# A change to a kernel

A Trainium2 kernel in raw Bass. Each change is traced through the code before it is run; then its result is given, and at the end why.

## The inputs

From the reference program:

~~~python
kernel_name = 'mk_prb_d2_jaxref_r8_e7b4b1'
~~~

The reference program's inputs, by name, type and shape:

~~~text
L0_attn_x: float32 [4, 1024, 128]
L0_attn_ln1_w: float32 [128]
L0_attn_ln1_b: float32 [128]
L0_attn_Wqk: float32 [32, 128]
L0_attn_bqk: float32 [32]
L0_attn_Wv: float32 [256, 128]
L0_attn_bv: float32 [256]
L0_attn_Wg: float32 [256, 128]
L0_attn_bg: float32 [256]
L0_attn_Wo: float32 [128, 256]
L0_attn_bo: float32 [128]
L0_attn_ln2_w: float32 [128]
L0_attn_ln2_b: float32 [128]
L0_attn_gamma: float32 [4, 32]
L0_attn_beta: float32 [4, 32]
L0_attn_pos_emb: float32 [65]
L0_ffn_centroids: float32 [64, 128]
L0_ffn_expert_biases: float32 [64]
L0_ffn_Ws_up: float32 [128, 64]
L0_ffn_Ws_down: float32 [64, 128]
L0_ffn_W_up: float32 [64, 128, 64]
L0_ffn_W_down: float32 [64, 64, 128]
L1_attn_Wv: float32 [128, 128]
L1_attn_bv: float32 [128]
L1_attn_Wo: float32 [128, 128]
L1_attn_bo: float32 [128]
L1_ffn_gate_w: float32 [8, 128]
L1_ffn_gate_b: float32 [8]
L1_ffn_w0: float32 [8, 256, 128]
L1_ffn_b0: float32 [8, 256]
L1_ffn_w1: float32 [8, 256, 128]
L1_ffn_b1: float32 [8, 256]
L1_ffn_w2: float32 [8, 128, 256]
L1_ffn_b2: float32 [8, 128]
~~~

## The kernel

This version passes the check below. Parts that the changes do not touch are left out, as marked.

~~~python
from contextlib import ExitStack
import numpy as np
import concourse.bass as bass
from concourse import mybir
ALU = mybir.AluOpType
ACT = mybir.ActivationFunctionType
AX = mybir.AxisListType
F32 = mybir.dt.float32
R32 = mybir.dt.float32r
P = 128
EPS = 1e-5
LOWEST = -3.0e38
CREDIT = 4
def shape_constants(N, QK):
    half = QK // 2
    pos = np.arange(N, dtype=np.float32)
    inv = (np.float32(10000.0) ** (-np.arange(half, dtype=np.float32) / np.float32(half))).astype(np.float32)
    ang = (pos[:, None] * inv[None, :]).astype(np.float32)
    sin, cos = np.sin(ang).astype(np.float32), np.cos(ang).astype(np.float32)
    heads = P // QK
    cos_t = np.tile(np.concatenate([cos, cos], 1).T, (heads, 1))
    sin_t = np.tile(np.concatenate([-sin, sin], 1).T, (heads, 1))
# ... lines 23 to 30 left out
def build_program(nc, a, out):
    B, N, D = a["x"].shape
    T = B * N
    SUB = T // P
    SB = N // P
    TB = 512
    NT = T // TB
    GROUP = 64
    E0 = a["centroids"].shape[1]
    PAIRS = E0 // 2
# ... lines 41 to 43 left out
    HV = a["bv0"].shape[1]
    H1 = HV // P
    U1 = 2 * E1
    HG = 4
    DK = 8
    NG = B * HG
    LAG = 3
    TURN = LAG + 2
    WCH = 4
    MAXIMA = 2 * 4 * HG * (N // TB)
    CARRY = 16
    SLOTS, T1, T0 = MAXIMA + 2, CARRY + 3, CARRY + 35
    PRO, PRO_T0 = MAXIMA - CARRY + 1, 38
    SLOTS_END = CARRY + 1
    OD_W = ("od_half0", "od_half1")
    MR = 3 * HG * DK
    AV0 = 17
    NI = N // 16
    SCALE = 1.0 / float(DK) ** 0.5
    ctx = ExitStack()
    with ctx:
# ... lines 65 to 73 left out
        sem = {n: ctx.enter_context(nc.semaphore("s_" + n)) for n in names}
        base = (nc.sbuf_base + 63) // 64 * 64
        KB = 1024
        place = {}
        def region(name, start, size):
            place[name] = [base + start, base + start + size]
        def sb(where, name, shape, dt=F32):
            at, end = place[where]
            size = 4 * int(np.prod(shape[1:]))
            size = (size + 31) // 32 * 32
            assert at + size <= end, (where, name, at + size - end)
            place[where][0] = at + size
            return nc.alloc_sbuf_tensor_at(name, shape, dt, offset=at)
        region("keep", 0, 54 * KB)
        region("ffn0_lo", 54 * KB, 33 * KB)
        region("ffn0_hi", 87 * KB, 33 * KB)
        region("gates", 120 * KB, 16 * KB)
        region("work", 136 * KB, 71 * KB + 512)
        region("attn0", 87 * KB, 33 * KB)
        region("attn0w", 120 * KB + 16 * KB, 71 * KB + 512)
        region("attn1b", 54 * KB, 48 * KB)
        region("ffn1c", 102 * KB, 2 * KB)
        region("gates1", 104 * KB, 16 * KB)
        region("v_all", 120 * KB, 16 * KB)
        region("ffn1_lo", 136 * KB, 24 * KB)
        region("attn1", 184 * KB, 23 * KB + 512)
        region("ffn1_hi", 160 * KB, 24 * KB)
        region("ffn1w", 184 * KB, 23 * KB + 512)
        region("ffn1v", 120 * KB, 16 * KB)
        region("ffn1x", 54 * KB, 48 * KB)
        region("prep1", 160 * KB, 44 * KB)
        region("prep1w", 204 * KB, 3 * KB + 512)
        X = sb("keep", "X", [P, SUB, D])
        XTH = sb("keep", "XTH", [P, T], R32)
        XTL = sb("keep", "XTL", [P, T], R32)
        IDN = sb("keep", "IDN", [P, P])
        PICK64 = sb("keep", "PICK64", [P, 64], R32)
        PICK8 = sb("keep", "PICK8", [16, 8], R32)
        COLS = sb("keep", "COLS", [P, 16])
        COL1 = sb("keep", "COL1", [P, 2 + 2 * U1])
        ST = sb("keep", "ST", [P, SB, 6])
        MV = sb("keep", "MV", [P, SB, 2])
        VE = sb("keep", "VE", [P, SB])
        SD = sb("keep", "SD", [P, SB])
        RS = sb("keep", "RS", [P, SB])
        STAGE = sb("keep", "STAGE", [P, 64 + 8])
        WUL_RAW = nc.alloc_sbuf_tensor_at("WUL_RAW", [P, E0 * 64 + 64], F32, offset=place["ffn0_lo"][0])
        WUL = sb("ffn0_lo", "WUL", [P, E0 * 64 + 64], R32)
        WDL_RAW = nc.alloc_sbuf_tensor_at("WDL_RAW", [P, UN0, D], F32, offset=place["ffn0_lo"][0])
        WDL = sb("ffn0_lo", "WDL", [P, UN0, D], R32)
        WUH = sb("ffn0_hi", "WUH", [P, E0 * 64 + 64], R32)
        WDH = sb("ffn0_hi", "WDH", [P, UN0, D], R32)
        CWT = sb("gates", "CWT", [P, T], R32)
        SU = [sb("work", f"SU{i}", [P, TB]) for i in range(2)]
        HF = [sb("work", f"HF{i}", [P, TB]) for i in range(3)]
        HH = [sb("work", f"HH{i}", [P, TB], R32) for i in range(3)]
        HL = [sb("work", f"HL{i}", [P, TB], R32) for i in range(3)]
        YF = sb("work", "YF", [P, TB])
        PICKW = sb("work", "PICKW", [P, E0, 64], R32)
        XN = sb("attn0", "XN", [P, SB, D])
        Z = sb("attn0", "Z", [P, SB, D])
        XF = sb("attn0", "XF", [P, N])
        ZF = sb("attn0", "ZF", [P, N])
        ZTH = sb("attn0", "ZTH", [P, N], R32)
        ZTL = sb("attn0", "ZTL", [P, N], R32)
        V = sb("attn0", "V", [P, SB, HV])
        w = "attn0w"
        WZR = nc.alloc_sbuf_tensor_at("WZR", [P, 2 * P + 2 * HV], F32, offset=place[w][0])
        WZL = sb(w, "WZL", [P, 2 * P + 2 * HV], R32)
        WZH = sb(w, "WZH", [P, 2 * P + 2 * HV], R32)
        WO0 = sb(w, "WO0", [P, H1, D])
        CEN = sb(w, "CEN", [P, E0])
        COS = sb(w, "COS", [P, N])
        SIN = sb(w, "SIN", [P, N])
        BVB = sb(w, "BVB", [P, HV])
        BOB = sb(w, "BOB", [P, D])
        L2W = sb(w, "L2W", [P, D])
        L2B = sb(w, "L2B", [P, D])
        EBB = sb(w, "EBB", [P, E0])
        BIAS = sb(w, "BIAS", [P, GROUP])
        SIG = sb(w, "SIG", [P, SB, E0])
        BI = sb(w, "BI", [P, SB, E0])
        CUT = sb(w, "CUT", [P, SB, E0])
        CS = sb(w, "CS", [P, SB, 2 * E0], R32)
        TOP8 = sb(w, "TOP8", [P, SB, 8])
        WS = sb(w, "WS", [P, 3, SB])
        QA = sb(w, "QA", [P, N])
        QB = sb(w, "QB", [P, N])
        G = sb(w, "G", [P, H1, N])
        AT = sb(w, "AT", [P, SB, P])
        TMP = sb(w, "TMP", [P, SB, GROUP])
        LK = sb(w, "LK", [P, SB, 32])
        KV = sb(w, "KV", [P, HV])
        QQ = sb(w, "QQ", [P, N])
        OG = sb(w, "OG", [P, H1, N])
        YT = sb(w, "YT", [P, SB, D])
        XN1 = sb("prep1", "XN1", [P, SB, D])
        XF1 = sb("prep1", "XF1", [P, N])
        XFP = sb("prep1", "XFP", [P, N])
        PF = sb("prep1", "PF", [P, N])
        PH = sb("prep1", "PH", [P, N], R32)
        PL = sb("prep1", "PL", [P, N], R32)
        WV1H = sb("prep1w", "WV1H", [P, D], R32)
        WV1L = sb("prep1w", "WV1L", [P, D], R32)
        WV1 = sb("prep1w", "WV1", [P, D])
        GW = sb("prep1w", "GW", [P, E1])
        GBB = sb("prep1w", "GBB", [P, E1])
        BVB1 = sb("prep1w", "BVB1", [P, D])
        LG = sb("prep1", "LG", [P, SB, 16])
        TOP2 = sb("prep1", "TOP2", [P, SB, 8])
        SEL2 = sb("prep1", "SEL2", [P, SB, 8])
        CUT2 = sb("prep1", "CUT2", [P, SB, 16])
        MASK2 = sb("prep1", "MASK2", [P, SB, E1])
        SH = sb("prep1", "SH", [P, SB, E1])
        EX = sb("prep1", "EX", [P, SB, E1])
        GM = sb("prep1", "GM", [P, SB, E1])
        GSUM = sb("prep1", "GSUM", [P, 2, SB])
        GATE = sb("prep1", "GATE", [P, SB, E1])
        GS = sb("keep", "GS", [P, SUB, 2 * E1], R32)
        V1 = sb("v_all", "V1", [P, NG, SB, HG, DK])
        L = [sb("attn1b", f"L{i}", [P, HG, N], R32) for i in range(2)]
        R = [sb("attn1", f"R{i}", [P, N], R32) for i in range(2)]
        EX1 = [sb("attn1b", f"EX1{i}", [P, 2 * TB]) for i in range(4)]
        VA = [sb("attn1", f"VA{i}", [P, SB, HG, 32]) for i in range(2)]
        MX = [sb("attn1", f"MX{i}", [P, 2, HG, 4, 2]) for i in range(2)]
        MN = [sb("attn1", f"MN{i}", [P, 2, HG * 4]) for i in range(2)]
        MH = [sb("attn1", f"MH{i}", [HG * 4, P], R32) for i in range(2)]
        ML = [sb("attn1", f"ML{i}", [HG * 4, P], R32) for i in range(2)]
        OSB = [sb("attn1", f"OSB{i}", [P, TB]) for i in range(2)]
        ONE = nc.alloc_sbuf_tensor_at("ONE", [P, N], R32, offset=base + 54 * KB + 32 * KB)
        F1 = E1 * 2 * P
        W1R = nc.alloc_sbuf_tensor_at("W1R", [P, 2, F1], F32, offset=place["ffn1_lo"][0])
        W1L = sb("ffn1_lo", "W1L", [P, 2, F1], R32)
        W2R = nc.alloc_sbuf_tensor_at("W2R", [P, U1, D], F32, offset=place["ffn1_lo"][0])
        W2L = sb("ffn1_lo", "W2L", [P, U1, D], R32)
# ... lines 209 to 211 left out
        OT = sb("ffn1v", "OT", [P, 2 * HG, NI])
        DT = sb("ffn1x", "DT", [P, 2 * HG, NI])
        B2R = sb("ffn1c", "B2R", [16, D])
        B2H = sb("ffn1c", "B2H", [16, D], R32)
        B2L = sb("ffn1c", "B2L", [16, D], R32)
        S1 = [sb("ffn1w", f"S1{i}", [P, TB]) for i in range(2)]
        AH = [sb("ffn1w", f"AH{i}", [P, TB]) for i in range(2)]
        HF1 = [sb("ffn1w", f"HF1{i}", [P, TB]) for i in range(2)]
        HH1 = [sb("ffn1v", f"HH1{i}", [P, TB], R32) for i in range(3)]
        HL1 = [sb("ffn1x", f"HL1{i}", [P, TB], R32) for i in range(3)]
        GTT = sb("gates1", "GTT", [16, T], R32)
        REC = sb("ffn1w", "REC", [P, TB])
        ON = sb("ffn1w", "ON", [P, TB])
        Y2 = sb("ffn1w", "Y2", [P, TB])
        FIN = sb("ffn1x", "FIN", [P, 4, D])
        phd = nc.dram_tensor("phd", [NG * 32, N], F32)
        pld = nc.dram_tensor("pld", [NG * 32, N], F32)
        od = nc.dram_tensor("od", [NG * HG, 32, N], F32)
        md = [nc.dram_tensor(f"md{i}", [2, 2, HG, TB], F32) for i in range(2)]
        PA, PB, PC, PD = [ctx.enter_context(nc.psum_tensor(n, [P, 2 * TB], F32)) for n in ("PA", "PB", "PC", "PD")]
        def bank(i):
            t = (PA, PB, PC, PD)[i // 2]
            return t[:, TB * (i % 2):TB * (i % 2) + TB]
        block = ctx.enter_context(nc.Block())
        def before(p, k, units):
            return p - k if p >= k else max(u for u in range(units) if u % k == p) - units
        def wu_cols(c):
            w = PAIRS // WCH * P
            return slice(w * c, w * c + w + (64 if c == WCH - 1 else 0))
        def wd_units(c):
            return slice(PAIRS // WCH * c, PAIRS // WCH * (c + 1))
        def w1_cols(c):
            return slice(U1 // WCH * P * c, U1 // WCH * P * (c + 1))
        def w2_units(c):
            return slice(U1 // WCH * c, U1 // WCH * (c + 1))
        def seq_of(at):
            idx, kind = at
            if kind == "pro":
                return ("turn", 0, 0) if idx == PRO_T0 else ("max", idx - (idx > PRO_T0), 0)
            if idx < CARRY:
                return "max", MAXIMA - CARRY + idx, 0
            if kind == "end" or idx == T1:
                return "turn", 1, 0
            if idx == T0:
                return "turn", 0, 1
            return "max", idx - CARRY - (idx > T1) - (idx > T0), 1
        def slot_bank(at):
            return bank(4 + (at[0] + (0 if at[1] == "pro" else PRO)) % 3)
        def nth(n=0, c=0):
            return n + (c + 1)
        def nth_free(n, c=0):
            return n + (c + 1 + CREDIT)
        def mm3(out, w, x, start, stop):
            nc.tensor.matmul(out, w[0], x[0], start=start, stop=False)
            nc.tensor.matmul(out, w[0], x[1], start=False, stop=False)
            return nc.tensor.matmul(out, w[1], x[0], start=False, stop=stop)
# ... lines 268 to 278 left out
        def _(sp):
            sp.sem_inc(sem["ph_w"], 16)
# ... lines 281 to 301 left out
            sp.wait_ge(sem["d_x"], nth_free(0, NT - 1))
            sp.dma_start(W1R[:, 0, :], a["w1"]).then_inc(sem["w2_in"], 16)
            sp.dma_start(W1R[:, 1, :], a["w0"]).then_inc(sem["w2_in"], 16)
            sp.dma_start(W2R[:], a["w2"].rearrange("(u p) d -> p u d", p=P)).then_inc(sem["w2_in"], 16)
            sp.dma_start(WO1[:], a["wo1"]).then_inc(sem["w2_in"], 16)
            sp.dma_start(B2R[:], a["b2"]).then_inc(sem["w2_in"], 16)
            with sp.Fori(0, B) as b:
                sp.wait_ge(sem["pl"], nth(b))
                sp.dma_start(phd[bass.ds(b * P, P), :], PH[:].bitcast(F32)).then_inc(sem["ph_w"], 16)
                sp.dma_start(pld[bass.ds(b * P, P), :], PL[:].bitcast(F32)).then_inc(sem["ph_w"], 16)
            sp.wait_ge(sem["ph_w"], 32 * B + 16)
            sp.wait_ge(sem["l_zero"], nth(0, 2))
            sp.wait_ge(sem["gs"], nth(0, B - 1))
            for par in range(2):
                for j in range(HG):
                    sp.dma_start(L[par][MR + j:MR + 2 * HG:HG, j, :].bitcast(F32), ONE[0:2, :].bitcast(F32)).then_inc(sem["lr"], 16)
            def load_lr(g, par):
                for r, (l, q) in enumerate(((phd, phd), (phd, pld), (pld, phd))):
                    sp.dma_start(R[par][HG * DK * r:HG * DK * (r + 1), :].bitcast(F32),
                                 q[bass.ds(g * 32, 32), :]).then_inc(sem["lr"], 16)
                    for j in range(HG):
                        rows = slice(HG * DK * r + DK * j, HG * DK * r + DK * j + DK)
                        sp.dma_start(L[par][rows, j, :].bitcast(F32), l[bass.ds(g * 32 + j * DK, DK), :]).then_inc(sem["lr"], 16)
            def maxima(g, half, par, slot):
                e = 2 * g + half
                sp.wait_ge(sem["red"], nth_free(slot))
                sp.dma_start(md[half][par, 0].rearrange("j (c q) -> (j c) q", q=P), MH[half][:].bitcast(F32)).then_inc(sem["m_w"], 16)
                sp.dma_start(md[half][par, 1].rearrange("j (c q) -> (j c) q", q=P), ML[half][:].bitcast(F32)).then_inc(sem["m_w"], 16)
                sp.wait_ge(sem["m_w"], e * 32 + 96)
                sp.dma_start(R[par][MR:MR + 2 * HG, TB * half:TB * half + TB].bitcast(F32),
                             md[half][par].rearrange("x j q -> (x j) q")).then_inc(sem["m_r"], 16)
            def store_out(g, half):
                sp.wait_ge(sem["osb"], nth_free(g * 2, half))
                sp.dma_start(od[bass.ds(g * HG, HG), :, TB * half:TB * half + TB].rearrange("h r q -> (h r) q"),
                             OSB[half][:]).then_inc(sem[OD_W[half]], 16)
            load_lr(0, 0)
            maxima(0, 0, 0, PRO_T0)
            with sp.Fori(0, NG // 2 - 1) as i:
                for par in range(2):
                    sp.wait_ge(sem["av"], (i * 2 + par) * 16 + AV0)
                    load_lr(i * 2 + (par + 1), 1 - par)
                    maxima(i * 2 + par, 1, par, (i * 2 + par) * SLOTS + (PRO + T1))
                    store_out(i * 2 + par, 0)
# ... lines 345 to 357 left out
            def load_heads(n):
                sp.wait_ge(sem["on"], n + 1)
                for t, x in ((OT, 0), (DT, DK)):
                    for h in range(2 * HG):
                        sp.dma_start(t[:, h, :], od[bass.ds(n * (2 * HG) + h, 1), x:x + DK, :].rearrange(
                            "h d (c i) -> c (h d) i", i=NI)).then_inc(sem["ot_in"], 16)
            def store_tile(n):
                sp.wait_ge(sem["fin"], nth_free(n))
                sp.dma_start(out[bass.ds(n * TB, TB), :].rearrange("(s p) d -> p s d", p=P), FIN[:]).then_inc(sem["out_s"], 16)
            load_heads(0)
            with sp.Fori(0, NT - 1) as i:
# ... lines 369 to 373 left out
        def _(pool):
            for name in ("xtl", "extl", "on"):
                pool.sem_inc(sem[name], 1)
            with pool.Fori(0, B) as b:
                pool.wait_ge(sem["xf"], nth(b))
                pool.tensor_copy(XTH[:, bass.ds(b * N, N)], XF[:]).then_inc(sem["xth"], 1)
                pool.wait_ge(sem["xth"], nth(b))
                pool.tensor_tensor(XTL[:, bass.ds(b * N, N)], XF[:], XTH[:, bass.ds(b * N, N)], ALU.subtract).then_inc(sem["xtl"], 1)
            pool.wait_ge(sem["og1"], nth(0, B - 1))
            pool.wait_ge(sem["cst"], nth(0, B - 1))
# ... lines 384 to 391 left out
            with pool.Fori(0, B) as b:
                pool.wait_ge(sem["exf"], nth(b))
                pool.tensor_copy(XTH[:, bass.ds(b * N, N)], XF1[:]).then_inc(sem["exth"], 1)
                pool.wait_ge(sem["exth"], nth(b))
                pool.tensor_tensor(XTL[:, bass.ds(b * N, N)], XF1[:], XTH[:, bass.ds(b * N, N)], ALU.subtract).then_inc(sem["extl"], 1)
            pool.wait_ge(sem["pl"], nth(0, B - 1))
            pool.wait_ge(sem["ph_w"], 32 * B + 16)
            pool.wait_ge(sem["gs"], nth(0, B - 1))
            for t in VA:
                pool.memset(t[:], 1.0).then_inc(sem["l_zero"], 1)
            pool.wait_ge(sem["l_zero"], nth(0, 4))
            def value_columns(g, par):
                pool.wait_ge(sem["av"], g * 16 + (AV0 - 16))
                pool.tensor_copy(VA[par][:, :, :, 0:DK],
                                 V1[:, bass.ds(g, 1), :, :, :].rearrange("p g s j d -> p (g s) j d")).then_inc(sem["va"], 1)
            value_columns(0, 0)
            pool.wait_ge(sem["w2_in"], 16 * 5)
# ... lines 409 to 420 left out
                pool.tensor_tensor(ON[:], OT[:].rearrange("p h i -> p (h i)"), REC[:], ALU.mult).then_inc(sem["on"], 1)
        def norm_stats(e, pre, x_of, n):
            for s in range(SB):
                last = nc.vector.bn_stats(ST[:, s, :], x_of(s))
            last.then_inc(sem[pre + "_own"], 1)
            e.wait_ge(sem[pre + "_own"], nth(n * 3, 0))
            e.sem_inc(sem["passed"], 1)
            for s in range(SB):
                last = nc.vector.bn_aggr(MV[:, s, :], ST[:, s, :])
            last.then_inc(sem[pre + "_own"], 1)
            e.wait_ge(sem[pre + "_own"], nth(n * 3, 1))
            nc.vector.tensor_scalar(VE[:], MV[:, :, 1], EPS, None, ALU.add).then_inc(sem[pre + "_var"], 1)
        def norm_apply(e, pre, x_of, out_of, done, n):
            e.wait_ge(sem[pre + "_std"], nth(n))
            nc.vector.reciprocal(RS[:], SD[:]).then_inc(sem[pre + "_own"], 1)
            e.wait_ge(sem[pre + "_own"], nth(n * 3, 2))
            for s in range(SB):
                last = nc.vector.tensor_scalar(out_of(s), x_of(s), MV[:, s, 0:1], RS[:, s:s + 1],
                                               ALU.subtract, ALU.mult)
            last.then_inc(sem[done], 1)
        def x_sub(b, s):
            return X[:, bass.ds(b * SB + s, 1), :].rearrange("p s d -> p (s d)")
        @block.vector
        def _(dve):
# ... lines 445 to 447 left out
            def x_stats(b):
                norm_stats(dve, "x", lambda s: x_sub(b, s), b)
            def x_apply(b):
                norm_apply(dve, "x", lambda s: x_sub(b, s), lambda s: XN[:, s, :], "xn", b)
            def z_stats(b):
                dve.wait_ge(sem["xn"], nth(b))
                norm_stats(dve, "z", lambda s: XN[:, s, :], b)
            def z_apply(b):
                norm_apply(dve, "z", lambda s: XN[:, s, :], lambda s: Z[:, s, :], "z", b)
            def turned_z(b):
                dve.wait_ge(sem["zt"], nth(b))
                ts(ZF[:], PB[:], COLS[:, 0:1], COLS[:, 1:2], ALU.mult, ALU.add).then_inc(sem["zf"], 1)
            def low_z(b):
                dve.wait_ge(sem["zth"], nth(b))
                tt(ZTL[:], ZF[:], ZTH[:], ALU.subtract).then_inc(sem["ztl"], 1)
            def batch(b, more):
# ... lines 464 to 483 left out
                dve.wait_ge(sem["lkt"], nth(b))
                cp(LK[:], PA[:, 0:SB * 32].rearrange("p (s c) -> p s c", c=32)).then_inc(sem["lk"], 1)
                dve.wait_ge(sem["st"], nth(b))
                for h in range(2):
# ... lines 488 to 551 left out
                dve.wait_ge(sem["yb"], nth(b))
                tt(X[:, bass.ds(b * SB, SB), :], X[:, bass.ds(b * SB, SB), :], YT[:], ALU.add).then_inc(sem["xr"], 1)
            dve.wait_ge(sem["x_in"], 16 * 1)
            x_stats(0)
            x_apply(0)
            z_stats(0)
            z_apply(0)
            dve.wait_ge(sem["c_in"], 16 * len(consts))
            cp(PICK64[:], STAGE[:, 0:64])
            cp(PICK8[:], STAGE[0:16, 64:72])
# ... lines 562 to 580 left out
            def low_half(n, q):
                u = q % UN0
                M = P if u < PAIRS else 64
                dve.wait_ge(sem["hi"], nth_free(n * UN0, q))
                dve.wait_ge(sem["down"], nth_free(n * UN0, q - 3))
                tt(HL[u % 3][0:M, :], HF[u % 3][0:M, :], HH[u % 3][0:M, :], ALU.subtract).then_inc(sem["lo"], 1)
            def add_experts(n):
                dve.wait_ge(sem["ytp"], nth(n))
                xs = X[:, bass.ds(n * 4, 4), :].rearrange("p s d -> p (s d)")
                tt(xs, xs, bank(6), ALU.add).then_inc(sem["d_x"], 1)
            def expert_tile(n, first):
                for p in range(UN0):
                    if p >= 2 or not first:
                        low_half(n, p - 2)
                    M = P if p < PAIRS else 64
# ... lines 596 to 617 left out
            def e_stats(b):
                norm_stats(dve, "e", lambda s: x_sub(b, s), b)
            def e_apply(b):
                norm_apply(dve, "e", lambda s: x_sub(b, s), lambda s: XN1[:, s, :], "exn", b)
            def batch2(b, more):
                if more:
                    e_stats(b + 1)
                if more:
                    dve.wait_ge(sem["ext"], nth(b))
                    e_apply(b + 1)
                dve.wait_ge(sem["lg"], nth(b))
                tt(LG[:, :, 0:E1], PD[:, 0:SB * E1].rearrange("p (s e) -> p s e", e=E1),
                   GBB[:].unsqueeze(1).to_broadcast([P, SB, E1]), ALU.add).then_inc(sem["route2"], 1)
                dve.wait_ge(sem["route2"], nth(b * 10, 0))
                dve.sem_inc(sem["passed"], 1)
                for s in range(SB):
                    last = nc.vector.max(TOP2[:, s, :], LG[:, s, 0:14])
                last.then_inc(sem["route2"], 1)
                dve.wait_ge(sem["route2"], nth(b * 10, 1))
                cp(SEL2[:, :, 0:2], TOP2[:, :, 0:2]).then_inc(sem["route2"], 1)
                tt(SH[:], LG[:, :, 0:E1], TOP2[:, :, 0:1].to_broadcast([P, SB, E1]), ALU.subtract).then_inc(sem["shift"], 1)
                dve.wait_ge(sem["route2"], nth(b * 10, 2))
                dve.sem_inc(sem["passed"], 1)
                for s in range(SB):
                    last = nc.vector.match_replace(out=CUT2[:, s, 0:14], in_to_replace=SEL2[:, s, :],
                                                   in_values=LG[:, s, 0:14], imm_value=-LOWEST)
                last.then_inc(sem["route2"], 1)
                dve.wait_ge(sem["route2"], nth(b * 10, 3))
                tt(MASK2[:], CUT2[:, :, 0:E1], LG[:, :, 0:E1], ALU.not_equal).then_inc(sem["route2"], 1)
                dve.wait_ge(sem["route2"], nth(b * 10, 4))
                dve.wait_ge(sem["ex"], nth(b))
                tt(GM[:], EX[:], MASK2[:], ALU.mult).then_inc(sem["route2"], 1)
                dve.wait_ge(sem["route2"], nth(b * 10, 5))
                nc.vector.tensor_reduce(GSUM[:, 0, :], GM[:], AX.X, ALU.add).then_inc(sem["route2"], 1)
                dve.wait_ge(sem["route2"], nth(b * 10, 6))
                nc.vector.reciprocal(GSUM[:, 1, :], GSUM[:, 0, :]).then_inc(sem["route2"], 1)
                dve.wait_ge(sem["route2"], nth(b * 10, 7))
                tt(GATE[:], GM[:], GSUM[:, 1, :].unsqueeze(2).to_broadcast([P, SB, E1]), ALU.mult).then_inc(sem["route2"], 1)
                dve.wait_ge(sem["route2"], nth(b * 10, 8))
                cp(GS[:, bass.ds(b * SB, SB), 0:E1], GATE[:]).then_inc(sem["route2"], 1)
                dve.wait_ge(sem["route2"], nth(b * 10, 9))
                tt(GS[:, bass.ds(b * SB, SB), E1:2 * E1], GATE[:], GS[:, bass.ds(b * SB, SB), 0:E1],
                   ALU.subtract).then_inc(sem["gs"], 1)
                dve.wait_ge(sem["vp"], nth(b))
                for g in range(HG):
                    x = 32 * g
                    last = tt(V1[:, bass.ds(b * HG + g, 1), :, :, :].rearrange("p g s j d -> p (g s) (j d)"),
                              PC[:].rearrange("p (s e) -> p s e", e=D)[:, :, x:x + 32],
                              BVB1[:, x:x + 32].unsqueeze(1).to_broadcast([P, SB, 32]), ALU.add)
                last.then_inc(sem["ve"], 1)
                dve.wait_ge(sem["pp"], nth(b))
                dve.wait_ge(sem["ph_w"], b * 32 + 16)
                ts(PF[:].rearrange("p (c i) -> p i c", i=NI), PB[:].rearrange("p (i c) -> p i c", i=NI),
                   COL1[:, 0:1], None, ALU.add).then_inc(sem["pf"], 1)
                dve.wait_ge(sem["ph"], nth(b))
                tt(PL[:], PF[:], PH[:], ALU.subtract).then_inc(sem["pl"], 1)
            e_stats(0)
            e_apply(0)
            with dve.Fori(0, B - 1) as b:
                batch2(b, True)
            batch2(B - 1, False)
            def slot(x, idx, g, par):
                mb = slot_bank(idx)
                kind, u, ahead = seq_of(idx)
                gp = (par + ahead) % 2
                dve.wait_ge(sem["mx"], nth_free(x))
                if kind == "max":
                    half, c4, j, h = u // 32, (u % 32) // 8, (u % 8) // 2, u % 2
                    nc.vector.tensor_reduce(MX[gp][:, half, j, c4, h:h + 1], mb, AX.X, ALU.max).then_inc(sem["red"], 1)
                    if u % 32 == 31:
                        dve.wait_ge(sem["red"], nth_free(x))
                        nc.vector.tensor_reduce(MN[gp][:, half, :], MX[gp][:, half, :, :, :].rearrange("p j c h -> p (j c) h"),
                                                AX.X, ALU.max, negate=True).then_inc(sem["neg"], 1)
                else:
                    e = (g + ahead) * 2 + u
# ... lines 693 to 706 left out
            def low_half(n, q):
                u = q % U1
                dve.wait_ge(sem["hi1"], nth_free(n * U1, q))
                dve.wait_ge(sem["dn1"], nth_free(n * U1, before(u, 3, U1) + q - u))
                tt(HL1[u % 3][:], HF1[u % 2][:], HH1[u % 3][:], ALU.subtract).then_inc(sem["lo1"], 1)
            def finish(n):
                dve.wait_ge(sem["ytp2"], nth(n))
                dve.wait_ge(sem["out_s"], n * 16 + 16)
                tt(FIN[:].rearrange("p s d -> p (s d)"), X[:, bass.ds(n * 4, 4), :].rearrange("p s d -> p (s d)"),
                   bank(6), ALU.add).then_inc(sem["fin"], 1)
            def expert_tile(n, first):
                u0 = n * U1
                for p in range(U1):
# ... lines 720 to 727 left out
                    dve.wait_ge(sem["lo1"], nth_free(u0, before(p, 2, U1)))
                    tt(HF1[p % 2][:], AH[p % 2][:], bank((4, 7)[p // 2 % 2]), ALU.mult).then_inc(sem["hf1"], 1)
                    if p >= 1 or not first:
                        low_half(n, p - 1)
                    if p == TURN + 1:
                        dve.wait_ge(sem["ot_in"], n * (4 * HG * 16) + 4 * HG * 16)
                        dve.wait_ge(sem["on"], n + 1)
# ... lines 735 to 743 left out
        def _(act):
# ... lines 745 to 747 left out
            def std(pre, b):
                act.wait_ge(sem[pre + "_var"], nth(b))
                fn(SD[:], VE[:], ACT.Sqrt).then_inc(sem[pre + "_std"], 1)
            def turned_x(b):
                act.wait_ge(sem["xt"], nth(b))
                act.wait_ge(sem["xtl"], b + 1)
                fn(XF[:], PA[:], copy).then_inc(sem["xf"], 1)
            def high_z(b):
                act.wait_ge(sem["zf"], nth(b))
                fn(ZTH[:], ZF[:], copy).then_inc(sem["zth"], 1)
            def weights_high():
                act.wait_ge(sem["ot1"], nth(0, B - 1))
                act.wait_ge(sem["xtl"], B + 1)
                act.wait_ge(sem["w_in"], 16 * 3)
                for c in range(WCH):
                    fn(WUH[:, wu_cols(c)], WUL_RAW[:, wu_cols(c)], copy).then_inc(sem["wu_h"], 1)
                    fn(WDH[:, wd_units(c), :], WDL_RAW[:, wd_units(c), :], copy).then_inc(sem["wd_h"], 1)
                fn(WDH[0:64, PAIRS, :], WDL_RAW[0:64, PAIRS, :], copy).then_inc(sem["wd_h"], 1)
            def batch(b, more):
                act.wait_ge(sem["aff"], nth(b))
                fn(SIG[:].rearrange("p s e -> p (s e)"), PC[:, 0:SB * E0], ACT.Sigmoid).then_inc(sem["sig"], 1)
                act.wait_ge(sem["qp"], nth(b))
                fn(QA[:], PB[:], ACT.Silu, bias=COLS[:, 2:3]).then_inc(sem["qa"], 1)
                act.wait_ge(sem["qs"], nth(b))
                fn(QB[:], PC[:], ACT.Silu, bias=COLS[:, 3:4]).then_inc(sem["qb"], 1)
                act.wait_ge(sem["vb1"], nth(b))
                fn(V[:, 0:4, :], V[:, 0:4, :], ACT.Silu).then_inc(sem["v1"], 1)
                act.wait_ge(sem["vb2"], nth(b))
                fn(V[:, 4:8, :], V[:, 4:8, :], ACT.Silu).then_inc(sem["v2"], 1)
                act.wait_ge(sem["g0p"], nth(b))
                fn(G[:, 0, :], PB[:], ACT.Silu, bias=COLS[:, 8:9]).then_inc(sem["g0"], 1)
                act.wait_ge(sem["g1p"], nth(b))
                fn(G[:, 1, :], PC[:], ACT.Silu, bias=COLS[:, 9:10]).then_inc(sem["g1"], 1)
                act.wait_ge(sem["kvp"], nth(b))
                fn(KV[32:64, :], PA[32:64, TB:TB + HV], copy, scale=1.0 / N).then_inc(sem["kv"], 1)
                if more:
                    std("x", b + 1)
                act.wait_ge(sem["cst"], nth(b))
                fn(CWT[:, bass.ds(b * N, N)], PD[:], copy).then_inc(sem["cwt"], 1)
                if more:
                    std("z", b + 1)
# ... lines 789 to 795 left out
            std("z", 0)
            act.wait_ge(sem["c_in"], 16 * len(consts))
            turned_x(0)
            high_z(0)
# ... lines 800 to 802 left out
            def high_half(n, q):
                u = q % UN0
                M = P if u < PAIRS else 64
                act.wait_ge(sem["hf"], nth_free(n * UN0, q))
                act.wait_ge(sem["down"], nth_free(n * UN0, q - 3))
                fn(HH[u % 3][0:M, :], HF[u % 3][0:M, :], copy).then_inc(sem["hi"], 1)
            def sums_out(n):
                act.wait_ge(sem["down"], nth_free(n * UN0, UN0 - 1))
                fn(YF[:], bank(5), copy).then_inc(sem["yt"], 1)
            def expert_tile(n, first):
                for p in range(UN0):
                    M = P if p < PAIRS else 64
                    if p == LAG and not first:
                        sums_out(n - 1)
                    act.wait_ge(sem["up"], nth_free(n * UN0, p))
                    act.wait_ge(sem["hf"], nth_free(n * UN0, before(p, 2, UN0)))
                    fn(SU[p % 2][0:M, :], bank(p % 3)[0:M, :], ACT.Silu).then_inc(sem["silu"], 1)
                    if p >= 1 or not first:
                        high_half(n, p - 1)
# ... lines 822 to 826 left out
            def batch2(b, more):
                act.wait_ge(sem["ext"], nth(b))
                act.wait_ge(sem["extl"], b + 1)
                fn(XF1[:], PA[:], copy).then_inc(sem["exf"], 1)
                fn(XFP[:].rearrange("p (c i) -> p c i", i=NI), PA[:].rearrange("p (i c) -> p c i", i=NI),
                   copy).then_inc(sem["xfp"], 1)
                if more:
                    std("e", b + 1)
                act.wait_ge(sem["shift"], nth(b))
                fn(EX[:], SH[:], ACT.Exp).then_inc(sem["ex"], 1)
                act.wait_ge(sem["pf"], nth(b))
                fn(PH[:], PF[:], copy).then_inc(sem["ph"], 1)
            std("e", 0)
            with act.Fori(0, B - 1) as b:
                batch2(b, True)
            batch2(B - 1, False)
            act.wait_ge(sem["gstp"], nth())
            for k, t in enumerate((PA, PB, PC, PD)):
                fn(GTT[:, N * k:N * k + N], t[0:2 * E1, :], copy).then_inc(sem["gt"], 1)
            def exps(s, k):
                for pair in range(2):
                    act.wait_ge(sem["sc"], nth_free(s * 2, 2 * k + pair))
                    act.wait_ge(sem["av"], s + (k - 1 + AV0))
                    fn(EX1[(2 * k + pair) % 4][:], (PA, PB)[pair][:], ACT.Exp, scale=SCALE).then_inc(sem["exq"], 1)
            def out_half(g, k):
                act.wait_ge(sem["av"], g * 16 + (k + 1 + AV0))
                act.wait_ge(sem[OD_W[k // 8]], g * 16 + 16)
                fn(OSB[k // 8][:], bank(7), copy).then_inc(sem["osb"], 1)
            act.wait_ge(sem["lr"], 16 * (2 * HG + 15))
            exps(0, 0)
# ... lines 857 to 868 left out
            def high_half(n, q):
                u = q % U1
                act.wait_ge(sem["hf1"], nth_free(n * U1, q))
                act.wait_ge(sem["dn1"], nth_free(n * U1, before(u, 3, U1) + q - u))
                fn(HH1[u % 3][:], HF1[u % 2][:], copy).then_inc(sem["hi1"], 1)
            def sums_out(n):
                act.wait_ge(sem["dn1"], nth_free(n * U1, U1 - 1))
                fn(Y2[:], bank(5), ACT.Identity, bias=COL1[:, 1:2]).then_inc(sem["y2s"], 1)
            def expert_tile(n, first):
                u0 = n * U1
                for p in range(U1):
                    if p == LAG and not first:
                        sums_out(n - 1)
                    act.wait_ge(sem["h1"], nth_free(u0, p))
                    act.wait_ge(sem["ah"], nth_free(u0, before(p, 2, U1)))
                    fn(S1[p % 2][:], bank(p % 2), ACT.Silu, bias=COL1[:, 2 + U1 + p:3 + U1 + p]).then_inc(sem["s1"], 1)
                    if p >= 1 or not first:
                        high_half(n, p - 1)
# ... lines 887 to 892 left out
        def _(pe):
# ... lines 894 to 912 left out
            def batch(b):
                pe.wait_ge(sem["zth"], nth(b))
                pe.wait_ge(sem["ztl"], nth(b))
                def project(dst, c0, done):
                    for h in range(2):
                        c = slice(TB * h, TB * h + TB)
                        last = mm3(dst[:, c], (WZH[:, c0:c0 + P], WZL[:, c0:c0 + P]), (ZTH[:, c], ZTL[:, c]), True, True)
                    last.then_inc(sem[done], 1)
                def values(dst, s0, done):
                    c = slice(2 * P, 2 * P + HV)
                    for s in range(4):
                        t = slice(P * (s0 + s), P * (s0 + s) + P)
                        last = mm3(dst[:, HV * s:HV * s + HV], (ZTH[:, t], ZTL[:, t]), (WZH[:, c], WZL[:, c]), True, True)
                    last.then_inc(sem[done], 1)
# ... lines 927 to 935 left out
                project(PC, 3 * P + HV, "g1p")
                pe.wait_ge(sem["c_in"], 16 * len(consts))
                pe.wait_ge(sem["qr"], nth(b))
                pe.wait_ge(sem["vb2"], nth(b))
# ... lines 940 to 986 left out
            def project_down(n, q):
                u = q % UN0
                M = P if u < PAIRS else 64
                pe.wait_ge(sem["lo"], nth_free(n * UN0, q))
                if u == 0:
                    pe.wait_ge(sem["yt"], nth_free(n, -1))
                mm3(bank(5), (WDH[0:M, u, :], WDL[0:M, u, :]), (HH[u % 3][0:M, :], HL[u % 3][0:M, :]),
                    u == 0, u == UN0 - 1).then_inc(sem["down"], 1)
            def turn_out(n):
                pe.wait_ge(sem["yt"], nth_free(n))
                pe.wait_ge(sem["d_x"], nth_free(n, -1))
                for s in range(4):
                    last = tr(bank(6)[:, P * s:P * s + P], YF[:, P * s:P * s + P], IDN[:])
                last.then_inc(sem["ytp"], 1)
            def expert_tile(n, first):
                tok = bass.ds(n * TB, TB)
                xh, xl = XTH[:, tok], XTL[:, tok]
                for p in range(UN0):
                    M = P if p < PAIRS else 64
# ... lines 1006 to 1008 left out
                    if M < P:
                        pe.wait_ge(sem["c_in"], 16 * len(consts))
                    pe.wait_ge(sem["silu"], nth_free(n * UN0, p - 3))
                    c = slice(P * p, P * p + M)
# ... lines 1013 to 1032 left out
            with pe.Fori(0, B) as b:
# ... lines 1034 to 1046 left out
                for h in range(2):
                    t = bass.ds(b * N + TB * h, TB)
                    last = mm3(PB[:, TB * h:TB * h + TB], (WV1H[:], WV1L[:]), (XTH[:, t], XTL[:, t]), True, True)
                last.then_inc(sem["pp"], 1)
            pe.wait_ge(sem["gs"], nth(0, B - 1))
            pe.wait_ge(sem["ve"], nth(0, B - 1))
            pe.wait_ge(sem["pf"], nth(0, B - 1))
            for s in range(SUB):
                last = tr((PA, PB, PC, PD)[s // SB][0:2 * E1, P * (s % SB):P * (s % SB) + P], GS[:, s, :].bitcast(F32), IDN[:])
            last.then_inc(sem["gstp"], 1)
            pe.wait_ge(sem["gt"], nth(0, 3))
            def scores(g, k, par, pair):
                half, kc = k // 8, k % 8
                if kc == 0 and pair == 0:
                    pe.wait_ge(sem["m_r"], g * 32 + 16 * (half + 1))
                pe.wait_ge(sem["exq"], nth_free(g * 32, 2 * (k - 1) + pair))
                for jj in range(2):
                    last = mm((PA, PB)[pair][:, TB * jj:TB * jj + TB], L[par][0:MR + 2 * HG, 2 * pair + jj, P * kc:P * kc + P],
                              R[par][0:MR + 2 * HG, TB * half:TB * half + TB], start=True, stop=True)
                last.then_inc(sem["sc"], 1)
            def products(g, k, par):
                half, kc = k // 8, k % 8
                if k == 0:
                    pe.wait_ge(sem["va"], nth(g))
                pe.wait_ge(sem["exq"], nth_free(g * 32, 2 * k + 1))
                if kc == 0:
                    pe.wait_ge(sem["osb"], nth_free(g * 2, half - 1))
                for j in range(HG):
                    last = mm(bank(7)[32 * j:32 * j + 32, :], VA[par][:, kc, j, :],
                              EX1[(2 * k + j // 2) % 4][:, TB * (j % 2):TB * (j % 2) + TB], start=(kc == 0), stop=(kc == 7))
                last.then_inc(sem["av"], 1)
            def pslot(x, idx, g, par):
                kind, u, ahead = seq_of(idx)
                gp = (par + ahead) % 2
                mb = slot_bank(idx)
                if not (idx[1] == "pro" and idx[0] < 3):
                    pe.wait_ge(sem["red"], nth_free(x, -3))
                if kind == "max":
                    if u == 0:
                        pe.wait_ge(sem["lr"], (g + ahead) * (15 * 16) + 16 * (2 * HG + 15))
                    c, j, h = u // 8, (u % 8) // 2, u % 2
                    mm(mb, L[gp][0:MR, j, P * c:P * c + P], R[gp][0:MR, TB * h:TB * h + TB],
                       start=True, stop=True).then_inc(sem["mx"], 1)
                else:
                    pe.wait_ge(sem["neg"], nth((g + ahead) * 2 + u))
                    tr(mb[0:HG * 4, 0:P], MN[gp][:, u, :], IDN[:]).then_inc(sem["mx"], 1)
            def group(g, par, kind):
                n_slots = SLOTS if kind == "body" else SLOTS_END
                for k in range(16):
                    mine = range(min(SLOTS * k // 16, n_slots), min(SLOTS * (k + 1) // 16, n_slots))
                    mid = (mine.start + mine.stop) // 2
                    for pair in range(2):
                        if k < 15:
                            scores(g, k + 1, par, pair)
                        elif kind == "body":
                            scores(g + 1, 0, 1 - par, pair)
                        for idx in (range(mine.start, mid), range(mid, mine.stop))[pair]:
                            pslot(g * SLOTS + (PRO + idx), (idx, kind), g, par)
                    products(g, k, par)
            pe.wait_ge(sem["ve"], nth(0, B - 1))
            for idx in range(PRO):
                pslot(idx, (idx, "pro"), 0, 0)
            for pair in range(2):
                scores(0, 0, 0, pair)
            with pe.Fori(0, NG // 2 - 1) as i:
                for par in range(2):
                    group(i * 2 + par, par, "body")
            group(NG - 2, 0, "body")
            group(NG - 1, 1, "end")
            pe.wait_ge(sem["w1_l"], nth(0, 2))
# ... lines 1117 to 1127 left out
                    pe.wait_ge(sem["on"], nth(n, 1))
# ... lines 1129 to 1131 left out
            def turn_out(n):
                pe.wait_ge(sem["y2s"], nth_free(n))
                pe.wait_ge(sem["fin"], nth_free(n, -1))
                for s in range(4):
                    last = tr(bank(6)[:, P * s:P * s + P], Y2[:, P * s:P * s + P], IDN[:])
                last.then_inc(sem["ytp2"], 1)
            def expert_tile(n, first):
# ... lines 1139 to 1141 left out
                for p in range(U1):
# ... lines 1143 to 1147 left out
                    if p % 2 == 0:
                        e = p // 2
                        pe.wait_ge(sem["c_in"], 16 * len(consts))
                        pe.wait_ge(sem["hf1"], nth_free(u0, 2 * e - 3))
                        mm(bank((4, 7)[e % 2]), PICK8[:, e:e + 1].to_broadcast([2 * E1, P]), GTT[:, tok],
# ... lines 1153 to 1163 left out
def kernel(**inputs):
# ... lines 1165 to 1168 left out
    B, N, D = x.shape
# ... lines 1170 to 1175 left out
    def four(m):
        return np.concatenate([m] * heads, 0)
# ... lines 1178 to 1205 left out
    for name, v in data.items():
        arrays["in_" + name] = np.ascontiguousarray(v)
        a[name] = nc.dram_tensor("in_" + name, v.shape, mybir.dt.from_np(v.dtype), kind="ExternalInput").ap()
    out = nc.dram_tensor("out_x", (B * N, D), F32, kind="ExternalOutput").ap()
# ... lines 1210 to 1213 left out
~~~

## The check

Each version is built for the chip and then run in the instruction-level simulator with its race detector on. The run must end, and the outputs must be finite and agree with the reference within bounds. A version can fail by a data race, a semaphore race, a deadlock, NaN or inf, wrong values, a read of memory that it has not written, or a refusal by the build. The simulator fills memory that was never written with NaN and refuses most reads of bytes that still belong to an earlier tile. The race detector takes semaphore waits and drains, with what follows from them, as order. Queue order serves between TensorE's matmuls and transposes, except in the row-tile case below; on another engine it does not order a compute instruction's write after an earlier compute instruction's read, whatever the distance. It also counts as data races, when nothing orders them, two engines on one PSUM bank and 32-partition quadrant, reads included; two matmuls from different row tiles of one tiling mode into one bank and quadrant; and two Pool instructions in which different Q7 cores both read or both write the same 16 partitions, the cores being counted from each operand's start partition. A wait on an engine's compute instruction covers its earlier compute instructions. Most reads of SBUF or PSUM bytes last written under another tensor's name are refused, padding included.

## Change 1, to the kernel above

~~~diff
--- before.py
+++ after.py
@@ -96,13 +96,14 @@
         region("gates1", 104 * KB, 16 * KB)
         region("v_all", 120 * KB, 16 * KB)
         region("ffn1_lo", 136 * KB, 24 * KB)
-        region("attn1", 184 * KB, 23 * KB + 512)
+        region("attn1", 184 * KB, 15 * KB)
+        region("attn1r", 199 * KB, 8 * KB + 512)
         region("ffn1_hi", 160 * KB, 24 * KB)
         region("ffn1w", 184 * KB, 23 * KB + 512)
         region("ffn1v", 120 * KB, 16 * KB)
         region("ffn1x", 54 * KB, 48 * KB)
-        region("prep1", 160 * KB, 44 * KB)
-        region("prep1w", 204 * KB, 3 * KB + 512)
+        region("prep1", 160 * KB, 27 * KB)
+        region("prep1w", 187 * KB, 3 * KB + 512)
         X = sb("keep", "X", [P, SUB, D])
         XTH = sb("keep", "XTH", [P, T], R32)
         XTL = sb("keep", "XTL", [P, T], R32)
@@ -192,14 +193,14 @@
         GS = sb("keep", "GS", [P, SUB, 2 * E1], R32)
         V1 = sb("v_all", "V1", [P, NG, SB, HG, DK])
         L = [sb("attn1b", f"L{i}", [P, HG, N], R32) for i in range(2)]
-        R = [sb("attn1", f"R{i}", [P, N], R32) for i in range(2)]
+        R = [sb("attn1r", f"R{i}", [P, N], R32) for i in range(2)]
         EX1 = [sb("attn1b", f"EX1{i}", [P, 2 * TB]) for i in range(4)]
         VA = [sb("attn1", f"VA{i}", [P, SB, HG, 32]) for i in range(2)]
+        OSB = [sb("attn1", f"OSB{i}", [P, TB]) for i in range(2)]
         MX = [sb("attn1", f"MX{i}", [P, 2, HG, 4, 2]) for i in range(2)]
         MN = [sb("attn1", f"MN{i}", [P, 2, HG * 4]) for i in range(2)]
         MH = [sb("attn1", f"MH{i}", [HG * 4, P], R32) for i in range(2)]
         ML = [sb("attn1", f"ML{i}", [HG * 4, P], R32) for i in range(2)]
-        OSB = [sb("attn1", f"OSB{i}", [P, TB]) for i in range(2)]
         ONE = nc.alloc_sbuf_tensor_at("ONE", [P, N], R32, offset=base + 54 * KB + 32 * KB)
         F1 = E1 * 2 * P
         W1R = nc.alloc_sbuf_tensor_at("W1R", [P, 2, F1], F32, offset=place["ffn1_lo"][0])
@@ -216,13 +217,13 @@
         B2L = sb("ffn1c", "B2L", [16, D], R32)
         S1 = [sb("ffn1w", f"S1{i}", [P, TB]) for i in range(2)]
         AH = [sb("ffn1w", f"AH{i}", [P, TB]) for i in range(2)]
-        HF1 = [sb("ffn1w", f"HF1{i}", [P, TB]) for i in range(2)]
         HH1 = [sb("ffn1v", f"HH1{i}", [P, TB], R32) for i in range(3)]
         HL1 = [sb("ffn1x", f"HL1{i}", [P, TB], R32) for i in range(3)]
         GTT = sb("gates1", "GTT", [16, T], R32)
         REC = sb("ffn1w", "REC", [P, TB])
         ON = sb("ffn1w", "ON", [P, TB])
         Y2 = sb("ffn1w", "Y2", [P, TB])
+        HF1 = [sb("ffn1w", f"HF1{i}", [P, TB]) for i in range(2)]
         FIN = sb("ffn1x", "FIN", [P, 4, D])
         phd = nc.dram_tensor("phd", [NG * 32, N], F32)
         pld = nc.dram_tensor("pld", [NG * 32, N], F32)
@@ -305,13 +306,7 @@
             sp.dma_start(W2R[:], a["w2"].rearrange("(u p) d -> p u d", p=P)).then_inc(sem["w2_in"], 16)
             sp.dma_start(WO1[:], a["wo1"]).then_inc(sem["w2_in"], 16)
             sp.dma_start(B2R[:], a["b2"]).then_inc(sem["w2_in"], 16)
-            with sp.Fori(0, B) as b:
-                sp.wait_ge(sem["pl"], nth(b))
-                sp.dma_start(phd[bass.ds(b * P, P), :], PH[:].bitcast(F32)).then_inc(sem["ph_w"], 16)
-                sp.dma_start(pld[bass.ds(b * P, P), :], PL[:].bitcast(F32)).then_inc(sem["ph_w"], 16)
-            sp.wait_ge(sem["ph_w"], 32 * B + 16)
             sp.wait_ge(sem["l_zero"], nth(0, 2))
-            sp.wait_ge(sem["gs"], nth(0, B - 1))
             for par in range(2):
                 for j in range(HG):
                     sp.dma_start(L[par][MR + j:MR + 2 * HG:HG, j, :].bitcast(F32), ONE[0:2, :].bitcast(F32)).then_inc(sem["lr"], 16)
@@ -322,6 +317,17 @@
                     for j in range(HG):
                         rows = slice(HG * DK * r + DK * j, HG * DK * r + DK * j + DK)
                         sp.dma_start(L[par][rows, j, :].bitcast(F32), l[bass.ds(g * 32 + j * DK, DK), :]).then_inc(sem["lr"], 16)
+            def store_halves(b):
+                sp.wait_ge(sem["pl"], nth(b))
+                sp.dma_start(phd[bass.ds(b * P, P), :], PH[:].bitcast(F32)).then_inc(sem["ph_w"], 16)
+                sp.dma_start(pld[bass.ds(b * P, P), :], PL[:].bitcast(F32)).then_inc(sem["ph_w"], 16)
+            store_halves(0)
+            sp.wait_ge(sem["ph_w"], 32 + 16)
+            load_lr(0, 0)
+            with sp.Fori(0, B - 1) as i:
+                store_halves(i + 1)
+            sp.wait_ge(sem["ph_w"], 32 * B + 16)
+            sp.wait_ge(sem["gs"], nth(0, B - 1))
             def maxima(g, half, par, slot):
                 e = 2 * g + half
                 sp.wait_ge(sem["red"], nth_free(slot))
@@ -334,7 +340,6 @@
                 sp.wait_ge(sem["osb"], nth_free(g * 2, half))
                 sp.dma_start(od[bass.ds(g * HG, HG), :, TB * half:TB * half + TB].rearrange("h r q -> (h r) q"),
                              OSB[half][:]).then_inc(sem[OD_W[half]], 16)
-            load_lr(0, 0)
             maxima(0, 0, 0, PRO_T0)
             with sp.Fori(0, NG // 2 - 1) as i:
                 for par in range(2):
@@ -841,7 +846,7 @@
                 batch2(b, True)
             batch2(B - 1, False)
             act.wait_ge(sem["gstp"], nth())
-            for k, t in enumerate((PA, PB, PC, PD)):
+            for k, t in ((2, PC), (3, PD), (0, PA), (1, PB)):
                 fn(GTT[:, N * k:N * k + N], t[0:2 * E1, :], copy).then_inc(sem["gt"], 1)
             def exps(s, k):
                 for pair in range(2):
@@ -1054,7 +1059,7 @@
             for s in range(SUB):
                 last = tr((PA, PB, PC, PD)[s // SB][0:2 * E1, P * (s % SB):P * (s % SB) + P], GS[:, s, :].bitcast(F32), IDN[:])
             last.then_inc(sem["gstp"], 1)
-            pe.wait_ge(sem["gt"], nth(0, 3))
+            pe.wait_ge(sem["gt"], nth(0, 1))
             def scores(g, k, par, pair):
                 half, kc = k // 8, k % 8
                 if kc == 0 and pair == 0:
@@ -1094,18 +1099,20 @@
                 n_slots = SLOTS if kind == "body" else SLOTS_END
                 for k in range(16):
                     mine = range(min(SLOTS * k // 16, n_slots), min(SLOTS * (k + 1) // 16, n_slots))
-                    mid = (mine.start + mine.stop) // 2
-                    for pair in range(2):
-                        if k < 15:
-                            scores(g, k + 1, par, pair)
-                        elif kind == "body":
-                            scores(g + 1, 0, 1 - par, pair)
-                        for idx in (range(mine.start, mid), range(mid, mine.stop))[pair]:
+                    cuts = [mine[0:1], mine[1:2], mine[2:-1], mine[max(2, len(mine) - 1):]]
+                    for part in range(4):
+                        for idx in cuts[part]:
                             pslot(g * SLOTS + (PRO + idx), (idx, kind), g, par)
-                    products(g, k, par)
+                        if part == 2:
+                            products(g, k, par)
+                        elif part < 2 and k < 15:
+                            scores(g, k + 1, par, part)
+                        elif part < 2 and kind == "body":
+                            scores(g + 1, 0, 1 - par, part)
             pe.wait_ge(sem["ve"], nth(0, B - 1))
             for idx in range(PRO):
                 pslot(idx, (idx, "pro"), 0, 0)
+            pe.wait_ge(sem["gt"], nth(0, 3))
             for pair in range(2):
                 scores(0, 0, 0, pair)
             with pe.Fori(0, NG // 2 - 1) as i:
~~~

### Trace

1. The hunks in order.
 - Regions: `attn1` shrinks to 184–199 KB, `attn1r` is new at 199–207.5 KB, `prep1` shrinks to 160–187 KB, and `prep1w` moves from 204 to 187 KB.
 - `R` moves to `attn1r`. `OSB` moves ahead of `MX`.
 - `HF1` moves behind `Y2` in `ffn1w`.
 - SP: the ones DMAs into `L` come before the `phd`/`pld` stores. Stores become `store_halves`, with `load_lr(0, 0)` after the first batch. The old call is removed.
 - ACT: `GTT` copies run PC, PD, PA, PB.
 - PE: the wait on `gt` becomes 2. In `group`, slots, scores and products are interleaved anew. The wait for 4 on `gt` moves behind the prologue.

2. Shapes. The `GTT` copies give T = 4N, and `XF` from a `[P, 2*TB]` PSUM tensor gives N = 1024. So B = 4, SB = 8, NG = 16, NT = 8. `W1L` and `W2L` take 3072·E1 bytes of 24 KB, and `PICK8` has 8 columns, so E1 = 8.

3. Space, in bytes.
 - `prep1`: six 4096-byte tensors make 24576. `LG` 512, `TOP2` 256, `SEL2` 256, `CUT2` 512, `MASK2`, `SH`, `EX`, `GM` 1024, `GSUM` 64 and `GATE` 256 make 2880. The total is 27456 of 27648.
 - `prep1w`: 512·4 + 32·2 = 2112 of 3584.
 - `attn1`: `VA` 8192, `OSB` 4096, `MX` 512, `MN` 256, `MH` 1024, `ML` 1024 make 15104 of 15360.
 - `attn1r`: 8192 of 8704.
 - `ffn1w`: the printed tensors make 18 KB of 23.5 KB.
 All fit.

4. Can `VA` (184–192 KB) destroy live `prep1` or `prep1w` bytes? The Pool memset waits `sem["pl"], nth(0, B - 1)` and `gs`. The small routing tensors end with the `gs` instruction. `BVB1` is read later, by the `ve` additions, but those precede `pl` on DVE, and a wait on an instruction covers earlier ones. `WV1H` and `WV1L` are read by PE for `pp`, on which DVE waits before `PF` and `PL`. `pl` of the last batch therefore closes every printed reader.

5. Does the early `load_lr(0, 0)` overwrite anything? `R[0]` is 199–203 KB, and `prep1` and `prep1w` now end below 190 KB. The earlier tenants `OG` and `YT` belong to the first attention, and SP has passed `d_x` for the last tile. `L[0]` is 54–70 KB, where `WUL` ended with the same `d_x`. The zeroing is covered by `sem["l_zero"], nth(0, 2)`, that is 3. The ones go to partitions 96–103 and the loads to 0–95.

6. Can the earlier `l_zero` wait hang? The Pool's printed memsets of `VA` are increments 4 and 5 and do wait for `ph_w`. The wait needs only 3. Those three increments sit in left-out lines. Pool waits for 5 right after its own two, so they come from lines ahead of that point, and the Pool lines left out there precede its batch loop. Nothing printed ties them to `ph_w`.

7. Is `phd` complete when read? `ph_w` starts with 16, and `store_halves(0)` adds 32. The wait `32 + 16` = 48 is met only by both full counts, since no later store has been issued. The Trainium skill's DMA page warns that two DMAs sharing a semaphore are told apart only at the full sum, and that is what is waited for. Store 1 needs `pl` = 2, and store 2 needs `pl` = 3, behind DVE's wait for 80. The last wait is 144, as before. Loads touch rows 0–31 while later stores touch rows 128 on.

8. `lr` reaching 368 no longer implies that all stores finished. Who could lean on that? ACT waits `lr`, then runs `exps(0, 0)`, which needs `sc`. PE's first scores need `m_r` ≥ 16, issued by SP in `maxima(0, 0, …)` after `ph_w` ≥ 144. So anything ACT writes after `exps(0, 0)` is still ordered. Pool waits 144 itself.

9. PSUM during the prologue. `gt` ≥ 2 means PC and PD are copied. `slot_bank` gives banks 4, 5 and 6, in PC and PD. ACT may still read PA and PB, banks 0–3. The Trainium skill's PSUM page makes collisions a matter of bank and quadrant, so these are apart. Bank 7 and `scores(0, 0, …)` come after `gt` ≥ 4. `GTT[:, N * k…]` keeps its k with its tensor.

10. `group` by hand, with SLOTS = 66.
 - k = 0 has slots 0–3: cuts 0, 1, 2, 3.
 - k = 7 is 28–32, with five slots: cuts 28; 29; 30, 31; 32.
 - In "end", k = 4 is `range(16, 17)`: the first cut holds 16 and the others are empty. Later k are empty.
 Every slot appears once, in the old order, so DVE's sequence matches.

11. Does the slot behind `products(g, 15)` meet SP's reload? For the printed waits to work, `out_half` at k = 7 must need eight products of its group, so `av` carries a credit of 17. SP's wait for `g * 16 + 17` then means group g−1's products are done. The trailing slot of g−1 is index 65, with `ahead` 1, and reads `L` and `R` of g. `load_lr(g + 1)` writes the other pair. There is no overlap.

12. Cycles. Slot 16 (k = 4) needs `lr` for g+1, issued before group g's own products matter. Slot 19 needs `neg` after slot 15. `scores` for half 1 is at k = 7, behind slot 19 at k = 4. Slot 51 falls in k = 12, ahead of scores at k = 15. `products(k)` still precede `scores(k + 2)`, as `exps` needs. No loop closes.

13. FFN aliases. `S1` and `AH` now lie over `VA`, last read by the final products. `h1` comes from later PE matmuls, which complete in program order per the Trainium skill's TensorE page. `HF1` at 198–202 KB lies over part of `ML` and `R`; the `m_w`, `m_r` and PE chain covers both. `Y2` over `MX`, `MN`, `MH` and `ML` has the same chain. `REC` and `ON` lie over `OSB`, whose last readers are the output DMAs. SP's waits on `od_half0` and `od_half1` ahead of `load_heads(0)` are in left-out lines. `load_heads` reads `od`, so such a wait is needed by the passing code at least for the last groups.

14. The old home of `prep1w`. In `attn0w`, summed with HV = 256 and E0 = 64, `YT` ends near 204.6 KB. Old `WV1`, `GW`, `GBB` and `BVB1` started at 205 KB, above every first-attention tensor. Now they lie at 188–189.1 KB, over `KV` and `QQ`. If their DMAs were issued before the first attention ended, this would break. The issuing lines are left out. `WV1H` already overlapped `YT`, so at least its writer follows that attention.

15. Forecast. No printed line yields a fault. The riskiest printed access is `VA` over `prep1w`, closed by `pool.wait_ge(sem["pl"], nth(0, B - 1))`. The remaining doubt is the unseen load time of the `prep1w` weights, with the `od` waits behind it. The version is expected to pass.

Verdict before the run: it passes the check (chance of passing: 76 in 100).

### Result

The version passed the check.

## Why change 1 passed

A near version failed with a data race:

~~~text
RaceCondition: Single-core race (core 0)
WRITE(HF11_181) without proper synchronization with prior op READ(OSB0_161) that updates s_od_half0 to 272, but this WRITE only waited on s_od_half0 >= 256. The prior op is SDMA packets on HWDGE queue of SP (qSPDynamicHW) engines 0,1,2,3,4,5,6,7,8,9,10,11,12,13,14,15 (#418 on engine 0).
Prior Instruction I-532 :  SP DMACopy wait:S[s_osb]>=35 out=[dt.float32@od_set+1966080:[[1024, 128], [1, 512]]] in=[dt.float32@OSB0_161_set:[[512, 128], [1, 512]]] queue=qSPDynamicHW mode=Copy oob_is_err=True cce_op=AluOpType.bypass single_packet=False ant_dge_precooked=True  update:S[s_od_half0]+=16
[cut]
~~~

From that version to this one:

~~~diff
--- before.py
+++ after.py
@@ -197,9 +197,9 @@
         EX1 = [sb("attn1b", f"EX1{i}", [P, 2 * TB]) for i in range(4)]
         VA = [sb("attn1", f"VA{i}", [P, SB, HG, 32]) for i in range(2)]
+        OSB = [sb("attn1", f"OSB{i}", [P, TB]) for i in range(2)]
         MX = [sb("attn1", f"MX{i}", [P, 2, HG, 4, 2]) for i in range(2)]
         MN = [sb("attn1", f"MN{i}", [P, 2, HG * 4]) for i in range(2)]
         MH = [sb("attn1", f"MH{i}", [HG * 4, P], R32) for i in range(2)]
         ML = [sb("attn1", f"ML{i}", [HG * 4, P], R32) for i in range(2)]
-        OSB = [sb("attn1", f"OSB{i}", [P, TB]) for i in range(2)]
         ONE = nc.alloc_sbuf_tensor_at("ONE", [P, N], R32, offset=base + 54 * KB + 32 * KB)
         F1 = E1 * 2 * P
@@ -218,5 +218,4 @@
         S1 = [sb("ffn1w", f"S1{i}", [P, TB]) for i in range(2)]
         AH = [sb("ffn1w", f"AH{i}", [P, TB]) for i in range(2)]
-        HF1 = [sb("ffn1w", f"HF1{i}", [P, TB]) for i in range(2)]
         HH1 = [sb("ffn1v", f"HH1{i}", [P, TB], R32) for i in range(3)]
         HL1 = [sb("ffn1x", f"HL1{i}", [P, TB], R32) for i in range(3)]
@@ -225,4 +224,5 @@
         ON = sb("ffn1w", "ON", [P, TB])
         Y2 = sb("ffn1w", "Y2", [P, TB])
+        HF1 = [sb("ffn1w", f"HF1{i}", [P, TB]) for i in range(2)]
         FIN = sb("ffn1x", "FIN", [P, 4, D])
         phd = nc.dram_tensor("phd", [NG * 32, N], F32)
~~~

The easiest place to break is the FFN tensors laid over `OSB`. Its last readers are the SP output DMAs, and ACT waits only `g * 16 + 16` on `od_half0`. For g = 15 that is 256, while the last store brings the count to 272.

In the near version `MX`, `MN`, `MH` and `ML` (2816 bytes) stood before `OSB`, so `OSB0` lay at 194.75–196.75 KB. `HF11` lay at 194–196 KB. DVE writes `HF1` in the first tile, before any `ot_in` wait, so it knew only 256. This is the message's pair, `WRITE(HF11_181)` against `READ(OSB0_161)`.

Here `OSB` directly follows `VA` at 192–196 KB. `HF1` comes after `Y2`, at 198–202 KB, over the end of `ML` and `R0`, whose readers end earlier. Over `OSB` now lie `REC` and `ON`. `ON` reads `OT`, which `load_heads` fills from `od`. `load_heads(0)` reads only heads 0–7, the output of groups 0 and 1, so its data alone does not call for the last store. If SP waits for all stores ahead of it, DVE's wait on `ot_in` carries that order. The SP wait and the writer of `REC` are left out, so that part is likely.

In the kernel before the change, `OSB` was at 202.75–206.75 KB, above every printed `ffn1w` tensor (end 202 KB). The rule, that a wait below the last store's count does not order a write after its read, comes from the message. The DMA page agrees that only the full increment means completion.

The trace in hindsight. Step 13 decides it. It places `REC` and `ON` over `OSB` correctly, but leaves the protection to unseen waits. It never says why `HF1` would have been the dangerous tenant: it is written before `ot_in`. Step 15 ranks `VA` over `prep1w` as the riskiest access; the near run shows the riskier place was `OSB`.

The byte sums (27456, 2112, 15104), 66 slots, `lr` 368, the `av` credit of 17 and the end of `YT` near 204.6 KB all recount.

Steps 6, 13 and 14 rested on left-out lines: the `l_zero` increments, the `od` waits and the time of the `prep1w` loads. The pass settles those three for the checker.

To carry over. When on-chip regions are repacked, list for each tensor still being read by an output DMA the tensors laid over it, and check that the first writer of each has, directly or through a chain, waited for the last store's full count. A buffer-reuse wait one store behind is not enough.
